# A change to a kernel

A Trainium2 kernel in raw Bass. Each change is traced through the code before it is run; then its result is given, and at the end why.

## The inputs

From the reference program:

~~~python
kernel_name = 'mk_metaformer_d1_conv_nhwc256_8ee2c2'
~~~

The reference program's inputs, by name, type and shape:

~~~text
x: float32 [4, 48, 48, 256]
L0_conv_sin: float32 [48, 48, 32]
L0_conv_cos: float32 [48, 48, 32]
L0_conv_mask: float32 [8, 2304, 2304]
L0_conv_Wq: float32 [256, 256]
L0_conv_bq: float32 [256]
L0_conv_Wk: float32 [256, 256]
L0_conv_bk: float32 [256]
L0_conv_Wv: float32 [256, 256]
L0_conv_bv: float32 [256]
L0_conv_dw_w: float32 [5, 5, 1, 256]
L0_conv_dw_b: float32 [256]
L0_conv_Wo: float32 [256, 256]
L0_conv_bo: float32 [256]
L0_ffn_W_gat: float32 [256, 16]
L0_ffn_att_src: float32 [4, 4]
L0_ffn_att_dst: float32 [4, 4]
L0_ffn_b_gat: float32 [16]
L0_ffn_ln_gamma: float32 [16]
L0_ffn_ln_beta: float32 [16]
L0_ffn_W1: float32 [4, 256, 512]
L0_ffn_b1: float32 [4, 512]
L0_ffn_W2: float32 [4, 512, 256]
L0_ffn_b2: float32 [4, 256]
L0_ffn_edge_index: int32 [2, 1048576]
~~~

## The kernel

This version passes the check below. Parts that the changes do not touch are left out, as marked.

~~~python
from contextlib import ExitStack
import numpy as np
import concourse.bass as bass
from concourse import mybir
F32 = mybir.dt.float32
F16 = mybir.dt.float16
BF16 = mybir.dt.bfloat16
I32 = mybir.dt.int32
I16 = mybir.dt.int16
U32 = mybir.dt.uint32
ALU = mybir.AluOpType
ACT = mybir.ActivationFunctionType
AX = mybir.AxisListType
REDUCE_MAX = bass.bass_isa.ReduceOp.max
B, H, W, C = 4, 48, 48, 256
NH, HD = 8, 32
N = H * W
M = B * N
P = 128
CC = C // P
TG = 3
GT = TG * P
GI = N // GT
# ... lines 24 to 32 stand in the diff
TR = HF + GHD
E = 1048576
EC = E // P
ET = 16
LO, HI = 6, 1536
NTILE = M // P
FC = GF // P
FG = 2
FT = FG * P
NFG = M // FT
# ... lines 43 to 49 left out
HALF = EC // 2
# ... lines 51 to 54 left out
class Steps:
    def __init__(self, eng, sem, start=0):
        self.eng, self.sem, self.start, self.n = eng, sem, start, 0
# ... lines 58 to 61 left out
    def mark(self, ins):
        self.n += 1
        ins.then_inc(self.sem, 1)
    def wait(self):
        self.eng.wait_ge(self.sem, self.start + self.n)
class Space:
    def __init__(self, nc, ctx, tag):
        self.nc, self.ctx, self.tag = nc, ctx, tag
    def sb(self, name, shape, dt=F32):
        return self.ctx.enter_context(self.nc.sbuf_tensor(f"{self.tag}_{name}", shape, dt))
    def ps(self, name, shape, dt=F32):
        return self.ctx.enter_context(self.nc.psum_tensor(f"{self.tag}_{name}", shape, dt))
    def sem(self, name):
        return self.ctx.enter_context(self.nc.semaphore(f"{self.tag}_{name}"))
def make_identity(pool, ident, sem):
    pool.memset(ident[:, :], 0.0).then_inc(sem, 1)
# ... lines 78 to 80 left out
def part_wait(eng, passed):
    eng.sem_inc(passed, 1)
def layernorm_stats(dve, step, x_tiles, stats, mean_var, tiles, passed):
    for t in range(tiles):
        step.mark(dve.bn_stats(stats[:, t, :], x_tiles[:, t, :]))
    step.wait()
    part_wait(dve, passed)
    for t in range(tiles):
        step.mark(dve.bn_aggr(mean_var[:, t, :], stats[:, t, :]))
    step.wait()
def reciprocal_root(dve, step, root, var, tmp, eps):
    step(dve.reciprocal(root[:, :], root[:, :]))
    step(dve.tensor_tensor(tmp[:, :], root[:, :], root[:, :], ALU.mult))
    step(dve.scalar_tensor_tensor(out=tmp[:, :], in0=var, scalar=eps, in1=tmp[:, :], op0=ALU.add, op1=ALU.mult))
    step(dve.tensor_scalar(tmp[:, :], tmp[:, :], -0.5, 1.5, ALU.mult, ALU.add))
# ... lines 96 to 101 stand in the diff
        x_in = [s.sb(f"x_in{i}", [P, TG, C]) for i in range(2)]
        x_norm = [s.sb(f"x_norm{i}", [P, TG, C]) for i in range(2)]
        stats = s.sb("stats", [P, TG, 6])
        mean_var = s.sb("mean_var", [P, TG, 2])
        rstd = s.sb("rstd", [P, TG])
        newton = s.sb("newton", [P, TG])
        ident = s.sb("ident", [P, P])
        xT = [s.sb(f"xT{i}", [P, CC, GT]) for i in range(2)]
        w = [s.sb(f"w{i}", [P, CC, C]) for i in range(5)]
        bias = s.sb("bias", [P, 5, CC])
        bv_row = s.sb("bv_row", [P, C])
        cos = s.sb("cos", [P, N])
        sin = s.sb("sin", [P, N])
# ... lines 115 to 119 left out
        hi = [[s.sb(f"hi{i}{j}", [P, CC, GT], F16) for j in range(2)] for i in range(2)]
        lo = [[s.sb(f"lo{i}{j}", [P, CC, GT], F16) for j in range(2)] for i in range(2)]
# ... lines 122 to 145 left out
        stored = [s.sem(f"stored{i}") for i in range(2)]
        zeroed = s.sem("zeroed")
        dve_s = s.sem("dve_s")
        passed = s.sem("passed")
# ... lines 150 to 157 left out
        def _(sp):
            for i, n in enumerate(["Wq", "Wq_swap", "Wk", "Wk_swap", "Wv"]):
                sp.dma_start(w[i][:, :, :], a[n].rearrange("(k p) n -> p k n", p=P)).then_inc(const_in, 16)
            for i, n in enumerate(["bq", "bq_swap", "bk", "bk_swap", "bv"]):
                sp.dma_start(bias[:, i, :], a[n]).then_inc(const_in, 16)
            sp.dma_start(bv_row[:, :], a["bv_row"].to_broadcast([P, C])).then_inc(const_in, 16)
            sp.dma_start(sign[:, :], a["sign"]).then_inc(const_in, 16)
            for r in range(P // HD):
                sp.dma_start(cos[r * HD:(r + 1) * HD, :], a["cos"]).then_inc(const_in, 16)
                sp.dma_start(sin[r * HD:(r + 1) * HD, :], a["sin"]).then_inc(const_in, 16)
            sp.wait_ge(zeroed, 1)
            pad = scr["v_pad"].rearrange("(m p) b n -> b p m n", p=P)
            for b in range(B):
                for row in (0, H + 2):
                    sp.dma_start(pad[b][:, :, row * W:(row + 2) * W],
                                 zeros[:, None, :].to_broadcast([P, CC, 2 * W])).then_inc(zeroed, 16)
            for g in range(NG):
# ... lines 175 to 178 left out
                sp.dma_start(pad[b][:, :, (gi * GR + 2) * W:(gi * GR + 2) * W + GT], v_chan[par][:, :, :])\
                    .then_inc(stored[par], 16)
                sp.dma_start(scr["v_rows"].rearrange("(g t p) c -> g p t c", t=TG, p=P)[g], v_tok[par][:, :, :])\
                    .then_inc(stored[par], 16)
                for i, name in enumerate(["q_parts", "k_parts"]):
                    dst = scr[name].rearrange("h s n -> (h s) n")[0:2 * C].rearrange("(s m p) n -> s p m n", m=CC, p=P)
                    sp.wait_ge(parts_ok, 2 * g + i + 1)
                    for sl, part in enumerate((hi, lo)):
                        sp.dma_start(dst[sl][:, :, tok:tok + GT], part[i][par][:, :, :]).then_inc(stored[par], 16)
            for par in range(2):
                sp.wait_ge(stored[par], 16 * STORES * NG // 2)
            sp.wait_ge(zeroed, 1 + 16 * 2 * B)
# ... lines 191 to 237 left out
        def _(act):
            def root(g):
                act.wait_ge(stats_ok, g + 1)
                act.activation(rstd[:, :], mean_var[:, :, 1], ACT.Sqrt, bias=eps[:, :]).then_inc(root_ok, 1)
            def take_turned(g):
                act.wait_ge(turn_done, g + 1)
                for m in range(CC):
                    act.activation(xT[g % 2][:, m, :], t_ps[:, m, :GT], ACT.Identity).then_inc(xT_ok, 1)
            act.sem_inc(lin_taken, LINS)
# ... lines 247 to 251 left out
            act.mul(bias[:, 2:4, :], bias[:, 2:4, :], HD ** -0.5).then_inc(act_const, 1)
            act.wait_ge(act_const, 1)
            for g in range(NG):
                par = g % 2
                for n in range(LINS):
# ... lines 257 to 262 left out
                    act.activation(lin[:, wi, m, :], o_ps[:, n % 4, :GT], ACT.Identity, bias=bias[:, wi, m:m + 1],
                                   scale=1.0 if wi < 2 else HD ** -0.5).then_inc(lin_taken, 1)
                if g + 2 < NG:
                    root(g + 2)
                if g >= 2:
                    act.wait_ge(stored[par], 16 * STORES * (g // 2))
                for m in range(CC):
                    act.wait_ge(lin_done, ALL * g + LINS + m + 1)
                    act.activation(v_chan[par][:, m, :], o_ps[:, 4 + m, :GT], ACT.Identity,
                                   bias=bias[:, 4, m:m + 1]).then_inc(chan_taken, 1)
                for n in range(2):
                    act.wait_ge(turned_ok, 2 * g + n + 1)
                    act.activation(hi[n][par][:, :, :], turned[n][:, :, :], ACT.Identity).then_inc(hi_ok, 1)
        @block.vector
        def _(dve):
# ... lines 278 to 280 left out
            def statistics(g):
                dve.wait_ge(x_ready[g % 2], 16 * (g // 2) + 16)
                layernorm_stats(dve, step, x_in[g % 2], stats, mean_var, TG, passed)
                dve.sem_inc(stats_ok, 1)
            def normalise(g):
# ... lines 286 to 294 left out
                dve.sem_inc(x_free, 1)
            def rotate(g, n):
                here = slice(g % GI * GT, (g % GI + 1) * GT)
# ... lines 298 to 304 left out
                dve.tensor_tensor(turned[n][:, :, :], turned[n][:, :, :], tmp[:, :, :],
                                  ALU.add).then_inc(turned_ok, 1)
                dve.wait_ge(turned_ok, 2 * g + n + 1)
                dve.sem_inc(lin_free, 1)
# ... lines 309 to 315 left out
            for g in range(NG):
# ... lines 317 to 323 left out
                if g >= 2:
                    dve.wait_ge(stored[par], 16 * STORES * (g // 2))
                dve.wait_ge(lin_done, ALL * g + ALL - 1)
                dve.tensor_tensor(v_tok[par][:, 0:2, :], o_ps[:, 4, :].rearrange("p (t c) -> p t c", t=2),
                                  bv_row[:, None, :].to_broadcast([P, 2, C]), ALU.add).then_inc(rows_taken, 1)
                dve.wait_ge(lin_done, ALL * g + ALL)
                dve.tensor_tensor(v_tok[par][:, 2, :], o_ps[:, 5, 0:C], bv_row[:, :], ALU.add).then_inc(rows_taken, 1)
                for n in range(2):
                    dve.wait_ge(hi_ok, 2 * g + n + 1)
                    dve.tensor_tensor(lo[n][par][:, :, :], turned[n][:, :, :], hi[n][par][:, :, :],
                                      ALU.subtract).then_inc(parts_ok, 1)
def attend(nc, a, scr):
    WHOLE = (4, 10, 16)
    UC = 9
    KC = N // 3
    EXP_LAG, TURN_LAG, AV_LAG = 4, 15, 4
    SPI = B * UC
    JPU, JPI = JM, B * JM
    ITER = NH * GI
    T_RING, PART_RING = 3, 9
    ctx = ExitStack()
    with ctx:
# ... lines 346 to 369 stand in the diff
        v_in = [s.sem(f"v_in{b}") for b in range(B)]
        mask_in = [s.sem(f"mask_in{t}") for t in range(TG)]
        score_done = s.sem("score_done")
        score_taken = s.sem("score_taken")
        max_ok = s.sem("max_ok")
        exp_ok = s.sem("exp_ok")
        turn_done = s.sem("turn_done")
        hi_ok = s.sem("hi_ok")
        lo_ok = s.sem("lo_ok")
        v_scaled = s.sem("v_scaled")
        v_hi_ok = s.sem("v_hi_ok")
# ... lines 381 to 389 stand in the diff
            if j % JPU in WHOLE:
                eng.wait_ge(hi_ok, it * JPI + j + 1)
            else:
                eng.wait_ge(lo_ok, it * splits(JPI) + splits(j + 1))
        block = ctx.enter_context(nc.Block())
        q_scr, k_scr = (scr[n].rearrange("h s n -> (h s) n")[0:2 * C].rearrange("(s c) n -> s c n", c=C)
                        for n in ("q_parts", "k_parts"))
        def loads(sp, h, g, new_head, first):
            it = h * GI + g
            for b in range(B):
                if b == 3:
                    for t in range(TG):
                        if not first:
                            sp.wait_ge(score_taken, 2 + SPI * it - UC + 3 * t + 3)
                        sp.dma_start(mask[t][:, :], a["mask"].rearrange("h (g t p) m -> h g t p m", t=TG, p=P)[h, g, t])\
                            .then_inc(mask_in[t], 16)
                if not first:
                    sp.wait_ge(score_done, SPI * it - SPI + UC * b + UC)
                for r in range(2):
                    sp.dma_start(q_sb[b][2 * HD * r:2 * HD * (r + 1), :],
                                 q_scr[r:r + 1, bass.ds(h * HD, HD), bass.ds(g * GT + b * N, GT)]
                                 .to_broadcast([2, HD, GT])).then_inc(q_in[b], 16)
                if new_head:
                    for r in range(2):
                        sp.dma_start(k_sb[b][2 * HD * r:2 * HD * (r + 1), :],
                                     k_scr[:, bass.ds(h * HD, HD), b * N:(b + 1) * N]).then_inc(k_in[b], 16)
        def load_v(sp, h):
            for b in range(B):
                if not (isinstance(h, int) and h == 0):
                    sp.wait_ge(v_ok[b], h)
                    part_wait(sp, passed)
# ... lines 421 to 424 left out
        def head(sp, h):
            loads(sp, h, 0, True, isinstance(h, int) and h == 0)
            if isinstance(h, int) and h == 0:
# ... lines 428 to 430 left out
            if not (isinstance(h, int) and h == NH - 1):
                load_v(sp, h + 1)
            with sp.Fori(V_AT, GI) as g:
                loads(sp, h, g, False, False)
        @block.sync
        def _(sp):
            head(sp, 0)
            with sp.Fori(1, NH - 1) as h:
                head(sp, h)
            head(sp, NH - 1)
        @block.gpsimd
# ... lines 442 to 458 stand in the diff
                pool.tensor_scalar(v_rows[b][:, :, :], v_rows[b][:, :, :], V_SCALE, None, ALU.mult).then_inc(v_scaled, 1)
                pool.wait_ge(v_scaled, h * B + b + 1)
                part_wait(pool, passed)
                pool.tensor_copy(v_sb[b][:, :, 0:HD], v_rows[b][:, :, :]).then_inc(v_hi_ok, 1)
                for i, j in enumerate(WHOLE):
# ... lines 464 to 473 stand in the diff
                    for b in range(B):
                        unit(h, g, b)
                for b in range(B):
                    unit(h, GI - 1, b)
                    parts_of_v(h + 1, b)
            with pool.Fori(0, GI) as g:
# ... lines 480 to 501 stand in the diff
            for k in ks:
                b, c = k // UC, k % UC
                if not (static and it >= ITER):
                    t, part = c // 3, c % 3
                    if c == 0:
                        pe.wait_ge(q_in[b], it * 32 + 32)
                        pe.wait_ge(k_in[b], h * 32 + 32)
                    pe.wait_ge(score_taken, it * SPI + k + 1)
                    for c0, n in ((0, 512), (512, KC - 512)):
                        last = pe.matmul(score_ps[k % 2][:, c0:c0 + n], q_sb[b][:, t * P:(t + 1) * P],
                                         k_sb[b][:, part * KC + c0:part * KC + c0 + n], start=True, stop=True)
                    last.then_inc(score_done, 1)
                for jj in range(2):
                    j = 2 * (k - TURN_LAG) + jj
                    if not (static and not 0 <= it * JPI + j < ITER * JPI):
                        tb, tj = j // JPU % B, j % JPU
                        if tj == 0:
                            pe.wait_ge(exp_ok, it * SPI + (j // JPU) * UC + UC)
                        if not (static and it * JPI + j < T_RING):
                            wait_chunk(pe, it, j - T_RING)
# ... lines 522 to 530 left out
        DRAIN = range(0, TURN_LAG + (AV_LAG + 1) // 2)
        @block.tensor
        def _(pe):
            pe.sem_inc(turn_done, JPI)
            pe.sem_inc(av_done, PART_RING)
            pe.wait_ge(ident_ok, 2)
            pe_steps(pe, 0, 0, True, 0, range(SPI))
            with pe.Fori(1, GI) as g:
                pe_steps(pe, 0, g, False, g, range(SPI))
            with pe.Fori(1, NH) as h:
                pe_steps(pe, h, 0, True, h * GI, range(SPI))
                with pe.Fori(1, GI) as g:
                    pe_steps(pe, h, g, False, h * GI + g, range(SPI))
            pe_steps(pe, NH, 0, True, ITER, DRAIN)
        def act_steps(act, it, ks):
            static = isinstance(it, int)
            for k in ks:
                e = k - EXP_LAG
                if not (static and not 0 <= it * SPI + e < ITER * SPI):
                    b, c = e // UC % B, e % UC
                    t, part = c // 3, c % 3
# ... lines 552 to 558 stand in the diff
                        tj = j % JPU
# ... lines 560 to 573 stand in the diff
            with act.Fori(1, ITER) as it:
                act_steps(act, it, range(SPI))
            act_steps(act, ITER, DRAIN)
        def dve_steps(dve, it, ks):
            static = isinstance(it, int)
            for k in ks:
                b, c = k // UC, k % UC
                if not (static and it >= ITER):
                    t, part = c // 3, c % 3
                    if b == 0 and part == 0:
                        dve.wait_ge(mask_in[t], it * 16 + 16)
                    dve.wait_ge(score_done, it * SPI + k + 1)
                    dve.wait_ge(turn_done, it * JPI + b * JPU + (part + 1) * JPU // 3)
# ... lines 587 to 620 stand in the diff
    def columns(q):
        off = q % 5 - 2
        here = slice(max(0, -off), W - max(0, off))
        return here, slice(here.start + off, here.stop + off)
# ... lines 625 to 632 stand in the diff
        yT = [s.sb(f"yT{i}", [P, CC, GT]) for i in range(2)]
        x2 = [s.sb(f"x2{i}", [P, TG, C]) for i in range(2)]
        x_norm = s.sb("x_norm", [P, TG, C])
        tT = [s.sb(f"tT{i}", [P, CC, GT]) for i in range(2)]
        node = [s.sb(f"node{i}", [P, TG, HF + 2 * GHD]) for i in range(2)]
        prod = s.sb("prod", [P, 2, TG, HF])
        stats = s.sb("stats", [P, TG, 6])
# ... lines 640 to 643 left out
        ident = s.sb("ident", [P, P])
        diag = s.sb("diag", [P, CC, NP, P])
        taps = s.sb("taps", [P, CC, TAPS])
        dw_b = s.sb("dw_b", [P, CC])
        wo = s.sb("wo", [P, CC, C])
        bo_row = s.sb("bo_row", [P, C])
        w_gat = s.sb("w_gat", [P, CC, HF])
        att_rows = s.sb("att_rows", [P, 2, HF])
        conv_ps = [s.ps(f"conv{m}", [P, 512]) for m in range(CC)]
        o_ps = s.ps("o_ps", [P, 4, C])
        t_ps = s.ps("t_ps", [P, CC, 512])
        h_ps = s.ps("h_ps", [P, TG, HF])
        ident_ok = s.sem("ident_ok")
        const_in = s.sem("const_in")
# ... lines 658 to 665 stand in the diff
        conv_done = s.sem("conv_done")
        yT_ok = s.sem("yT_ok")
        o_done = s.sem("o_done")
        x2_ok = s.sem("x2_ok")
        stats_ok = s.sem("stats_ok")
        root_ok = s.sem("root_ok")
        norm_ok = s.sem("norm_ok")
        turn_done = s.sem("turn_done")
        tT_ok = s.sem("tT_ok")
        h_done = s.sem("h_done")
        node_ok = s.sem("node_ok")
        stored = [s.sem(f"stored{i}") for i in range(2)]
        dve_s = s.sem("dve_s")
        passed = s.sem("passed")
        NCONST = 8
        x_v = a["x"].rearrange("(g t p) c -> g p t c", t=TG, p=P)
# ... lines 682 to 687 stand in the diff
            sp.dma_start(taps[:, :, :], a["dw_w"]).then_inc(const_in, 16)
            sp.dma_start(dw_b[:, :], a["dw_b"]).then_inc(const_in, 16)
            sp.dma_start(wo[:, :, :], a["Wo"].rearrange("(k p) n -> p k n", p=P)).then_inc(const_in, 16)
            sp.dma_start(bo_row[:, :], a["bo_row"].to_broadcast([P, C])).then_inc(const_in, 16)
            sp.dma_start(w_gat[:, :, :], a["W_gat"].rearrange("(k p) n -> p k n", p=P)).then_inc(const_in, 16)
# ... lines 693 to 711 stand in the diff
            with sp.Fori(0, B) as b:
                with sp.Fori(0, GI // 2) as gp:
                    for par in range(2):
                        sp.wait_ge(in_free, b * GI + gp * 2 + par + 1)
                        load(b, gp * 2 + par, b * GI + gp * 2 + par, par)
            sp.wait_ge(in_free, NG + 1)
            load(0, 0, 0, 0)
        @block.gpsimd
        def _(pool):
            make_identity(pool, ident, ident_ok)
            pool.wait_ge(const_in, 16 * NCONST)
            with pool.Fori(0, NG // 2) as i:
                for par in range(2):
# ... lines 725 to 728 left out
                    pool.tensor_tensor(x_res[par][:, :, :], x_res[par][:, :, :],
                                       bo_row[:, None, :].to_broadcast([P, TG, C]), ALU.add).then_inc(x_res_ok, 1)
# ... lines 731 to 738 left out
        def _(act):
            def turn(g, par):
                act.wait_ge(turn_done, g + 1)
                for m in range(CC):
                    act.activation(tT[par][:, m, :], t_ps[:, m, :GT], ACT.Identity).then_inc(tT_ok, 1)
                act.wait_ge(tT_ok, 2 * g + 2)
                act.dma_start(tT_v[:, :, bass.ds(g * GT, GT)], tT[par][:, :, :]).then_inc(stored[par], 16)
            def store_nodes(g, par):
                act.wait_ge(node_ok, g + 1)
                act.dma_start(node_v[g], node[par][:, :, :]).then_inc(stored[par], 16)
            def one(g, i, par, first):
# ... lines 750 to 752 left out
                act.dma_start(x2_v[g], x2[par][:, :, :]).then_inc(stored[par], 16)
                act.wait_ge(stats_ok, g + 1)
                act.activation(rstd[:, :], mean_var[:, :, 1], ACT.Sqrt, bias=eps[:, :]).then_inc(root_ok, 1)
                if not first:
                    store_nodes(g - 1, 1 - par)
            def close():
                turn(NG - 1, 1)
                store_nodes(NG - 1, 1)
            pairs(act, one, close)
            for par in range(2):
                act.wait_ge(stored[par], 48 * NG // 2)
# ... lines 764 to 777 stand in the diff
                for t in range(TG):
                    for m in range(CC):
                        last = pe.transpose(t_ps[:, m, t * P:(t + 1) * P], x_norm[:, t, m * P:(m + 1) * P], ident[:, :])
                last.then_inc(turn_done, 1)
                pe.wait_ge(tT_ok, 2 * g + 2)
                for t in range(TG):
# ... lines 784 to 787 left out
            def one(g, i, par, first):
                pe.wait_ge(yT_ok, 2 * g + 2)
                if not first:
                    pe.wait_ge(x2_ok, g)
                for t in range(TG):
                    for k in range(CC):
                        last = pe.matmul(o_ps[:, t, :], yT[par][:, k, t * P:(t + 1) * P], wo[:, k, :],
# ... lines 795 to 799 left out
            pe.wait_ge(const_ok, 1)
            pe.wait_ge(const_in, 16 * NCONST)
            conv(0, 0, 0)
            pairs(pe, one, lambda: turn(NG - 1, 1))
        @block.vector
        def _(dve):
# ... lines 806 to 814 stand in the diff
                for n, q in enumerate(PE_TAPS):
                    last = dve.tensor_scalar(diag[:, m, n, :], ident[:, :], taps[:, m, q:q + 1], None, ALU.mult)
            last.then_inc(const_ok, 1)
            def add_taps(par, taps_of):
                for q in taps_of:
                    for m in range(CC):
                        view = win[par][:, m, :].rearrange("p (r w) -> p r w", w=W)
                        here, there = columns(q)
                        sums = acc[:, m, :].rearrange("p (r w) -> p r w", w=W)
                        step(dve.scalar_tensor_tensor(out=sums[:, :, here], in0=view[:, q // 5:q // 5 + GR, there],
                                                      scalar=taps[:, m, q:q + 1], in1=sums[:, :, here],
# ... lines 826 to 842 stand in the diff
                dve.wait_ge(h_done, g + 1)
                dve.tensor_copy(node[par][:, :, 0:HF], h_ps[:, :, :])
                for k in range(2):
                    step(dve.tensor_tensor(prod[:, k, :, :], h_ps[:, :, :],
                                           att_rows[:, k, None, :].to_broadcast([P, TG, HF]), ALU.mult))
                for k in range(2):
                    last = dve.tensor_reduce(node[par][:, :, HF + k * GHD:HF + (k + 1) * GHD],
                                             prod[:, k, :, :].rearrange("p t (h x) -> p t h x", x=NX), AX.X, ALU.add)
                last.then_inc(node_ok, 1)
            begin_mix(0, 0)
# ... lines 853 to 859 stand in the diff
                dve.wait_ge(o_done, g + 1)
                dve.wait_ge(x_res_ok, g + 1)
                if not (isinstance(i, int) and i == 0):
                    dve.wait_ge(stored[par], 48 * i)
                dve.tensor_tensor(x2[par][:, :, :], o_ps[:, 0:TG, :], x_res[par][:, :, :], ALU.add).then_inc(x2_ok, 1)
                dve.wait_ge(x2_ok, g + 1)
                dve.sem_inc(x_free, 1)
                layernorm_stats(dve, step, x2[par], stats, mean_var, TG, passed)
                dve.sem_inc(stats_ok, 1)
# ... lines 869 to 884 left out
def combine(nc, scr, out):
# ... lines 886 to 901 left out
    for name, shape in (("last_keys", (P, LAST_COLS)),):
        scr[name] = nc.dram_tensor(f"scr_{name}", shape, I32, kind="Internal").ap()
    ctx = ExitStack()
    with ctx:
# ... lines 906 to 909 left out
        kind, way, moves = (move_space[:, i * EC:(i + 1) * EC] for i in range(3))
# ... lines 911 to 917 left out
        def carve(space, at, *dims):
            size = int(np.prod(dims))
            names = " ".join(f"d{k}" for k in range(len(dims)))
            view = space[:, at:at + size]
            if len(dims) > 1:
                view = view.rearrange(f"p ({names}) -> p {names}", **{f"d{k}": d for k, d in enumerate(dims)})
# ... lines 924 to 930 left out
        for i in range(B_RING):
            view, at = carve(halves, at, HI)
            one_hi.append(view)
        for i in range(L_RING):
            view, at = carve(halves, at, ET, P)
            at_p.append(view)
            view, at = carve(halves, at, ET, NTILE)
# ... lines 938 to 941 left out
        for i in range(RING):
            view, at = carve(floats, at, NX, FG, C)
            y_all.append(view)
            view, at = carve(floats, at, FG, C)
# ... lines 946 to 948 left out
        for i in range(2):
            view, at = carve(words, at, NTILE, HF)
            work.append(view)
        sums, at = carve(words, at, NTILE, TR)
# ... lines 953 to 974 left out
        lo = s.sb("lo", [P, ET])
        hi = s.sb("hi", [P, ET])
# ... lines 977 to 982 left out
        part = [s.sb(f"part{i}", [P, ET, TR], F16) for i in range(3)]
# ... lines 984 to 996 left out
        ident = s.sb("ident", [P, P])
# ... lines 998 to 1005 left out
        acc = s.ps("acc", [P, 3, 512])
# ... lines 1007 to 1009 left out
        turn_ps = [acc[:, n, :] for n in range(3)]
# ... lines 1011 to 1023 left out
        passed = s.sem("passed")
# ... lines 1025 to 1045 left out
        evac_ok = s.sem("evac_ok")
# ... lines 1047 to 1090 left out
        def _(sp):
            sp.dma_start(nodes[:, :, :], scr["nodes"].rearrange("(t p) f -> p t f", p=P)).then_inc(const_in, 16)
            for dst, n in ((b_gat, "b_gat"), (gamma, "ln_gamma"), (beta, "ln_beta")):
                sp.dma_start(dst[:, :], a[n].to_broadcast([P, HF])).then_inc(const_in, 16)
            sp.dma_start(eps[:, :], a["ln_eps"].to_broadcast([P, 1])).then_inc(const_in, 16)
# ... lines 1096 to 1100 left out
            def load_group(g, slot):
                sp.wait_ge(h_done, NX * 2 * (g + 1))
                sp.dma_start(tT[slot][:, :, :],
                             scr["tT"].rearrange("(m p) n -> p m n", p=P)[:, :, bass.ds(g * FT, FT)]).then_inc(t_in[slot], 16)
# ... lines 1105 to 1112 left out
            for x in range(NX):
                sp.dma_start(w2[:, x, :, :], a["W2"][x].rearrange("(k p) c -> p k c", p=P)).then_inc(weights_in, 16)
                sp.dma_start(b2_row[:, x, :], a["b2"][x:x + 1, :].to_broadcast([P, C])).then_inc(weights_in, 16)
            for i in range(2):
                sp.sem_inc(y_stored[i], 16)
# ... lines 1118 to 1142 left out
            for g in range(G_PACK + G_EDGE, NFG):
# ... lines 1144 to 1147 left out
                if g == NFG - 2:
                    sp.wait_ge(evac_ok, 1)
# ... lines 1150 to 1156 left out
        def _(pool):
# ... lines 1158 to 1175 left out
            def body(c, slot):
                for par in range(2):
                    pool.wait_ge(decoded, 2 * c + par + 1)
                    pool.wait_ge(weight_ok, 2 * c + par + 1)
                    part_wait(pool, passed)
# ... lines 1181 to 1189 left out
        def _(act):
            act.wait_ge(exp_in, 1)
            act.sem_inc(gelu_ok, 2)
            act.activation(loops[:, :, HF:], work[0][:, :, 0:GHD], ACT.Exp)
            act.activation(last_val[:, :, HF:], work[1][:, :, 0:GHD], ACT.Exp).then_inc(exp_out, 1)
# ... lines 1195 to 1198 left out
            def gelu(g, e):
                act.wait_ge(y_done, 1 + g * NX + e)
                for h in range(2):
                    act.wait_ge(h_done, 2 * NX * 2 + (g * NX + e) * 2 + h + 1)
                    for c in range(2):
                        last = act.activation(hidden[e % 2][:, 2 * h + c, :], h_ps[:, h, c, :], ACT.Gelu,
                                              bias=b1[:, e, 2 * h + c:2 * h + c + 1])
# ... lines 1206 to 1210 left out
            def body(c, slot):
                for par in range(2):
                    act.wait_ge(logit_ok, 2 * c + par + 1)
                    act.activation(val[:, :, HF:], logit[:, :, :], ACT.Exp).then_inc(exp_out, 1)
# ... lines 1215 to 1230 left out
            act.activation(small[2][:, :], small[1][:, :], ACT.Sqrt, bias=eps[:, :]).then_inc(root_out, 1)
# ... lines 1232 to 1234 left out
            act.activation(gates[:, :, :], score[:, :, :], ACT.Exp).then_inc(root_out, 1)
# ... lines 1236 to 1241 left out
        def _(pe):
            pe.sem_inc(h_done, 2 * NX * 2)
            pe.sem_inc(y_done, 2)
# ... lines 1245 to 1309 left out
            for n in range(3):
                pe.matmul(acc[:AROWS, n, :], zeros[:, 0:AROWS], zeros[:, :], start=False, stop=True,
                          skip_group_check=True)
            pe.matmul(times_ps[:, 0:NTILE], zeros[:, 0:P], zeros[:, 0:NTILE], start=False, stop=True,
                      skip_group_check=True).then_inc(acc_done, 1)
# ... lines 1315 to 1318 left out
            pe.wait_ge(evac_ok, 1)
# ... lines 1320 to 1334 left out
        def _(dve):
            step = Steps(dve, dve_s)
            def take_output(g, e):
                dve.wait_ge(y_stored[e % 2], 16 + 16 * (g * (NX // 2) + e // 2))
                dve.wait_ge(y_done, 2 + g * NX + e + 1)
                dve.tensor_tensor(y[e % 2][:, :, :], y_ps[e % 2][:, :, :],
                                  b2_row[:, e, None, :].to_broadcast([P, FG, C]), ALU.add).then_inc(y_taken, 1)
# ... lines 1342 to 1352 left out
            dve.tensor_reduce(peak[:, :], src_logit.rearrange("p t h -> p h t"), AX.X, ALU.max).then_inc(peak_ok, 1)
# ... lines 1354 to 1364 left out
            dve.sem_inc(table_ok, 1)
# ... lines 1366 to 1369 left out
            dve.sem_inc(exp_in, 1)
# ... lines 1371 to 1375 left out
            dve.sem_inc(limit_ok, 1)
            dve.wait_ge(weights_in, 16 * NWEIGHTS)
            dve.sem_inc(y_taken, 2)
# ... lines 1379 to 1382 left out
            dve.sem_inc(wide_ok, 1)
# ... lines 1384 to 1390 left out
            dve.sem_inc(weight_ok, 2)
            take_output(0, 2)
            take_output(0, 3)
            def indices(i, par):
# ... lines 1395 to 1397 left out
                dve.sem_inc(keys_free, 1)
# ... lines 1399 to 1432 left out
            def process(n, i, par, parts, dt, g):
# ... lines 1434 to 1449 left out
                whole = val
                for k in range(parts - 1):
# ... lines 1452 to 1455 left out
                    whole = rest
# ... lines 1457 to 1503 left out
            def shift(rows, d, half):
                end = min(HALF * (half + 1), EC - d)
                here, there = slice(HALF * half, end), slice(HALF * half + d, end + d)
# ... lines 1507 to 1665 left out
def metaformer(nc, a, out):
# ... lines 1667 to 1675 left out
    scr = {n: nc.dram_tensor(f"scr_{n}", shape, dt, kind="Internal").ap() for n, (shape, dt) in shapes.items()}
# ... lines 1677 to 1694 left out
~~~

## The check

Each version is built for the chip and then run in the instruction-level simulator with its race detector on. The run must end, and the outputs must be finite and agree with the reference within bounds. A version can fail by a data race, a semaphore race, a deadlock, NaN or inf, wrong values, a read of memory that it has not written, or a refusal by the build. The simulator fills memory that was never written with NaN and refuses most reads of bytes that still belong to an earlier tile.

## Change 1, to the kernel above

~~~diff
--- before.py
+++ after.py
@@ -24,9 +24,9 @@
 NG = M // GT
 GR = GT // W
 PH, PW = H + 4, W + 4
-VS = 3 * HD
+VS = 2 * HD + 1
 V_SCALE = 64.0
-P_SHIFT = 14 * float(np.log(2.0))
+P_SCALE = float(1 << 14)
 JM = N // P
 NX, GF, GHD = 4, 512, 4
 HF = GHD * NX
@@ -96,6 +96,7 @@
     step(dve.tensor_tensor(root[:, :], root[:, :], tmp[:, :], ALU.mult))
 def project_and_pack(nc, a, scr):
     scr["v_rows"] = nc.dram_tensor("scr_v_rows", (M, C), F32, kind="Internal").ap()
+    scr["att_rows"] = nc.dram_tensor("scr_att_rows", (M, C), F32, kind="Internal").ap()
     ctx = ExitStack()
     with ctx:
         s = Space(nc, ctx, "qkv")
@@ -346,24 +347,26 @@
         s = Space(nc, ctx, "att")
         q_sb = [s.sb(f"q{b}", [P, GT], F16) for b in range(B)]
         k_sb = [s.sb(f"k{b}", [P, N], F16) for b in range(B)]
-        v_sb = [s.sb(f"v{b}", [P, JM, VS], F16) for b in range(B)]
+        v_sb = [s.sb(f"v{b}", [P, JM, VS + 1], F16) for b in range(B)]
         mask = [s.sb(f"mask{t}", [P, N]) for t in range(TG)]
         prob = [s.sb(f"prob{b}", [P, TG, N]) for b in range(B)]
         row_max = [s.sb(f"row_max{i}", [P, TG, 3]) for i in range(2)]
         neg_max = [s.sb(f"neg_max{i}", [P, TG]) for i in range(2)]
-        shift = s.sb("shift", [P, 3])
-        junk = s.sb("junk", [P, 3])
         pair = [s.sb(f"pair{i}", [P, 2 * GT], F16) for i in range(PART_RING)]
         hi = [p[:, 0:GT] for p in pair]
         lo = [p[:, GT:] for p in pair]
         whole = [p[:, :].bitcast(F32) for p in pair]
         v_rows = [s.sb(f"v_rows{b}", [P, JM, HD]) for b in range(B)]
-        v_whole = [s.sb(f"v_whole{b}", [P, len(WHOLE), VS]) for b in range(B)]
-        out_sb = [s.sb(f"out{i}", [VS, GT]) for i in range(2)]
+        v_whole = [s.sb(f"v_whole{b}", [P, len(WHOLE), HD + 1]) for b in range(B)]
+        out_sb = [s.sb(f"out{i}", [P, TG, VS]) for i in range(2)]
+        over = [s.sb(f"over{i}", [P, TG]) for i in range(2)]
+        out_sum = s.sb("out_sum", [P, TG, HD])
+        att_sb = [s.sb(f"att{i}", [P, TG, HD]) for i in range(2)]
         ident = s.sb("ident", [P, P])
         score_ps = [s.ps(f"score{i}", [P, 1024]) for i in range(2)]
         turn_ps = [s.ps(f"turn{i}", [P, 512]) for i in range(T_RING)]
-        out_ps = s.ps("out_ps", [P, 512])
+        out_bank = s.ps("out_ps", [P, 512])
+        out_ps = [out_bank[:, i * 256:i * 256 + TG * VS].rearrange("p (t v) -> p t v", v=VS) for i in range(2)]
         ident_ok = s.sem("ident_ok")
         q_in = [s.sem(f"q_in{b}") for b in range(B)]
         k_in = [s.sem(f"k_in{b}") for b in range(B)]
@@ -381,9 +384,12 @@
         v_ok = [s.sem(f"v_ok{b}") for b in range(B)]
         av_done = s.sem("av_done")
         evac_ok = s.sem("evac_ok")
+        joined = s.sem("joined")
+        over_ok = s.sem("over_ok")
+        att_ok = s.sem("att_ok")
         stored = [s.sem(f"stored{i}") for i in range(2)]
-        shift_ok = s.sem("shift_ok")
         passed = s.sem("passed")
+        OVER_AT = 6
         def splits(j):
             return j // JPU * (JPU - len(WHOLE)) + sum(1 for k in range(j % JPU) if k not in WHOLE)
         def wait_chunk(eng, it, j):
@@ -442,17 +448,27 @@
         def _(pool):
             make_identity(pool, ident, ident_ok)
             for b in range(B):
-                pool.memset(v_whole[b][:, :, HD:2 * HD], 0.0)
-                pool.memset(v_whole[b][:, :, 2 * HD:], 1.0)
+                pool.memset(v_whole[b][:, :, HD:], V_SCALE)
+                pool.memset(v_sb[b][:, :, HD:HD + 1], V_SCALE)
+            att_v = scr["att_rows"].rearrange("(b g t p) (h d) -> b g h p t d", b=B, t=TG, p=P, d=HD)
             def unit(h, g, b):
                 u = (h * GI + g) * B + b
                 pool.wait_ge(evac_ok, u + 1)
-                dst = scr["att"].rearrange("k (h d) n -> h k d n", d=HD)
-                for k in range(2):
-                    pool.dma_start(dst[h, k, :, bass.ds(g * GT + b * N, GT)],
-                                   out_sb[b % 2][k * HD:(k + 1) * HD, :]).then_inc(stored[b % 2], 16)
-                pool.dma_start(scr["att_sum"][bass.ds(h, 1), bass.ds(g * GT + b * N, GT)],
-                               out_sb[b % 2][2 * HD:2 * HD + 1, :]).then_inc(stored[b % 2], 16)
+                part_wait(pool, passed)
+                pool.tensor_tensor(out_sum[:, :, :], out_sb[b % 2][:, :, 0:HD], out_sb[b % 2][:, :, HD + 1:], ALU.add)\
+                    .then_inc(joined, 1)
+                pool.wait_ge(stored[b % 2], 16 * ((h * GI + g) * (B // 2) + b // 2))
+                part_wait(pool, passed)
+                pool.wait_ge(joined, u + 1)
+                part_wait(pool, passed)
+                pool.wait_ge(over_ok, u + 1)
+                part_wait(pool, passed)
+                pool.tensor_tensor(att_sb[b % 2][:, :, :], out_sum[:, :, :],
+                                   over[b % 2][:, :, None].to_broadcast([P, TG, HD]), ALU.mult)\
+                    .then_inc(att_ok, 1)
+                pool.wait_ge(att_ok, u + 1)
+                part_wait(pool, passed)
+                pool.dma_start(att_v[b, g, h], att_sb[b % 2][:, :, :]).then_inc(stored[b % 2], 16)
             def parts_of_v(h, b):
                 pool.wait_ge(v_in[b], h * 16 + 16)
                 part_wait(pool, passed)
@@ -464,10 +480,9 @@
                     pool.tensor_copy(v_whole[b][:, i, 0:HD], v_rows[b][:, j, :])
                 pool.wait_ge(v_hi_ok, h * B + b + 1)
                 part_wait(pool, passed)
-                pool.tensor_tensor(v_sb[b][:, :, HD:2 * HD], v_rows[b][:, :, :], v_sb[b][:, :, 0:HD], ALU.subtract)\
+                pool.tensor_tensor(v_sb[b][:, :, HD + 1:VS], v_rows[b][:, :, :], v_sb[b][:, :, 0:HD], ALU.subtract)\
                     .then_inc(v_ok[b], 1)
             for b in range(B):
-                pool.memset(v_sb[b][:, :, 2 * HD:], 1.0)
                 parts_of_v(0, b)
             with pool.Fori(0, NH - 1) as h:
                 with pool.Fori(0, GI - 1) as g:
@@ -480,22 +495,26 @@
                 for b in range(B):
                     unit(NH - 1, g, b)
             for i in range(2):
-                pool.wait_ge(stored[i], 48 * ITER * B // 2)
+                pool.wait_ge(stored[i], 16 * ITER * B // 2)
         def multiply(pe, h, new_head, it, j):
             ab, aj = j // JPU % B, j % JPU
             if aj == 0:
                 if not (new_head and j < 0 and isinstance(h, int) and h == 0):
                     pe.wait_ge(v_ok[ab], h + (0 if new_head and j < 0 else 1))
-                if not (isinstance(it, int) and it * B + j // JPU == 0):
-                    pe.wait_ge(evac_ok, it * B + j // JPU)
+                if not (isinstance(it, int) and it * B + j // JPU <= 1):
+                    pe.wait_ge(evac_ok, it * B + j // JPU - 1)
             wait_chunk(pe, it, j)
             if aj in WHOLE:
-                last = pe.matmul(out_ps[:VS, :GT], v_whole[ab][:, WHOLE.index(aj), :],
-                                 whole[aj % PART_RING], start=(aj == 0), stop=(aj == JPU - 1))
+                for t in range(TG):
+                    last = pe.matmul(out_ps[ab % 2][:, t, 0:HD + 1], whole[aj % PART_RING][:, t * P:(t + 1) * P],
+                                     v_whole[ab][:, WHOLE.index(aj), :], start=False, stop=False,
+                                     skip_group_check=True)
             else:
                 for part in (hi, lo):
-                    last = pe.matmul(out_ps[:VS, :GT], v_sb[ab][:, aj, :], part[aj % PART_RING],
-                                     start=(aj == 0 and part is hi), stop=(aj == JPU - 1 and part is lo))
+                    for t in range(TG):
+                        last = pe.matmul(out_ps[ab % 2][:, t, :], part[aj % PART_RING][:, t * P:(t + 1) * P],
+                                         v_sb[ab][:, aj, 0:VS], start=(aj == 0 and part is hi and t == 0),
+                                         stop=(aj == JPU - 1 and part is lo and t == TG - 1), skip_group_check=True)
             last.then_inc(av_done, 1)
         def pe_steps(pe, h, g, new_head, it, ks):
             static = isinstance(it, int)
@@ -552,7 +571,8 @@
                     if part == 0:
                         act.wait_ge(max_ok, it * B * TG + e // 3 + 1)
                     span = prob[b][:, t, part * KC:(part + 1) * KC]
-                    act.activation(span, span, ACT.Exp, bias=neg_max[b % 2][:, t:t + 1]).then_inc(exp_ok, 1)
+                    act.activation(span, span, ACT.Exp, bias=neg_max[b % 2][:, t:t + 1], scale=-1.0)\
+                        .then_inc(exp_ok, 1)
                 for jj in range(2):
                     j = 2 * (k - TURN_LAG) + jj
                     if not (static and not 0 <= it * JPI + j < ITER * JPI + AV_LAG):
@@ -560,14 +580,15 @@
                         if not (static and not 0 <= it * JPI + j < ITER * JPI):
                             act.wait_ge(turn_done, JPI + it * JPI + j + 1)
                             part = (whole if tj in WHOLE else hi)[tj % PART_RING]
-                            act.activation(part[:, :], turn_ps[tj % T_RING][:, :GT], ACT.Identity)\
+                            act.activation(part[:, :], turn_ps[tj % T_RING][:, :GT], ACT.Identity, scale=P_SCALE)\
                                 .then_inc(hi_ok, 1)
                         if tj == AV_LAG - 1 and not (static and it * JPI + j < JPU):
                             u = j // JPU - 1
                             ub = u % B
                             act.wait_ge(av_done, PART_RING + it * JPI + (u + 1) * JPU)
-                            act.wait_ge(stored[ub % 2], 48 * (it * 2 + u // 2))
-                            act.activation(out_sb[ub % 2][:, :], out_ps[:VS, :GT], ACT.Identity).then_inc(evac_ok, 1)
+                            if not (static and it * B + u < 2):
+                                act.wait_ge(att_ok, it * B + u - 1)
+                            act.activation(out_sb[ub % 2][:, :, :], out_ps[ub % 2], ACT.Identity).then_inc(evac_ok, 1)
         @block.scalar
         def _(act):
             act_steps(act, 0, range(SPI))
@@ -587,34 +608,38 @@
                     part_wait(dve, passed)
                     dve.tensor_tensor_reduce(out=prob[b][:, t, part * KC:(part + 1) * KC],
                                              in0=score_ps[k % 2][:, :KC], in1=mask[t][:, part * KC:(part + 1) * KC],
-                                             scale=1.0, scalar=-3e38, op0=ALU.add, op1=ALU.max,
+                                             scale=-1.0, scalar=3e38, op0=ALU.add, op1=ALU.min,
                                              accum_out=row_max[b % 2][:, t, part:part + 1]).then_inc(score_taken, 1)
-                    if part == 2:
-                        dve.wait_ge(score_taken, 2 + it * SPI + k + 1)
-                        part_wait(dve, passed)
-                        dve.tensor_tensor_reduce(out=junk[:, :], in0=row_max[b % 2][:, t, :], in1=shift[:, :],
-                                                 scale=-1.0, scalar=3e38, op0=ALU.add, op1=ALU.min,
-                                                 accum_out=neg_max[b % 2][:, t:t + 1]).then_inc(max_ok, 1)
+                if c % 3 == 0 and not (static and it * SPI + k == 0):
+                    rb, rt = (k - 1) // UC % B, (k - 1) % UC // 3
+                    dve.wait_ge(score_taken, 2 + it * SPI + k)
+                    part_wait(dve, passed)
+                    dve.tensor_reduce(neg_max[rb % 2][:, rt:rt + 1], row_max[rb % 2][:, rt, :], AX.X, ALU.min)\
+                        .then_inc(max_ok, 1)
                 for jj in range(2):
                     j = 2 * (k - TURN_LAG) + jj
                     if not (static and not 0 <= it * JPI + j < ITER * JPI) and j % JPU not in WHOLE:
                         tj = j % JPU
                         dve.wait_ge(hi_ok, it * JPI + j + 1)
-                        dve.tensor_tensor(lo[tj % PART_RING][:, :], turn_ps[tj % T_RING][:, :GT],
-                                          hi[tj % PART_RING][:, :], ALU.subtract).then_inc(lo_ok, 1)
+                        dve.scalar_tensor_tensor(out=lo[tj % PART_RING][:, :], in0=turn_ps[tj % T_RING][:, :GT],
+                                                 scalar=P_SCALE, in1=hi[tj % PART_RING][:, :], op0=ALU.mult,
+                                                 op1=ALU.subtract).then_inc(lo_ok, 1)
+                    if j % JPU == OVER_AT and not (static and not JPU <= it * JPI + j < (ITER + 1) * JPI):
+                        u = j // JPU - 1
+                        dve.wait_ge(evac_ok, it * B + u + 1)
+                        part_wait(dve, passed)
+                        dve.reciprocal(over[u % 2][:, :], out_sb[u % 2][:, :, HD]).then_inc(over_ok, 1)
         @block.vector
         def _(dve):
             dve.sem_inc(score_taken, 2)
-            dve.memset(shift[:, :], -P_SHIFT).then_inc(shift_ok, 1)
-            dve.wait_ge(shift_ok, 1)
             dve_steps(dve, 0, range(SPI))
             with dve.Fori(1, ITER) as it:
                 dve_steps(dve, it, range(SPI))
             dve_steps(dve, ITER, DRAIN)
 def mix_and_normalise(nc, a, scr):
     TAPS = 25
-    PE_TAPS = [17] + [q for q in range(13, TAPS) if q != 17]
-    DVE_TAPS = list(range(13))
+    PE_TAPS = [17] + [q for q in range(14, TAPS) if q != 17]
+    DVE_TAPS = [2] + [q for q in range(14) if q != 2]
     EARLY = 3
     WIN = (GR + 4) * W
     NP = len(PE_TAPS)
@@ -625,8 +650,7 @@
     ctx = ExitStack()
     with ctx:
         s = Space(nc, ctx, "mix")
-        att = [s.sb(f"att{i}", [P, 3, CC, GT]) for i in range(2)]
-        denom = s.sb("denom", [P, NH * M // P])
+        att = [s.sb(f"att{i}", [P, TG, C]) for i in range(2)]
         win = [s.sb(f"win{i}", [P, CC, WIN]) for i in range(2)]
         x_res = [s.sb(f"x_res{i}", [P, TG, C]) for i in range(2)]
         acc = s.sb("acc", [P, CC, GT])
@@ -658,8 +682,6 @@
         const_ok = s.sem("const_ok")
         in_ready = [s.sem(f"in_ready{i}") for i in range(2)]
         in_free = s.sem("in_free")
-        denom_in = s.sem("denom_in")
-        denom_ok = s.sem("denom_ok")
         x_ready = s.sem("x_ready")
         x_free = s.sem("x_free")
         x_res_ok = s.sem("x_res_ok")
@@ -682,6 +704,7 @@
         x2_v = scr["x2"].rearrange("(g t p) c -> g p t c", t=TG, p=P)
         node_v = scr["nodes"].rearrange("(g t p) f -> g p t f", t=TG, p=P)
         tT_v = scr["tT"].rearrange("(m p) n -> p m n", p=P)
+        att_v = scr["att_rows"].rearrange("(g t p) c -> g p t c", t=TG, p=P)
         block = ctx.enter_context(nc.Block())
         @block.sync
         def _(sp):
@@ -693,19 +716,8 @@
             sp.dma_start(att_rows[:, 0, :], a["att_src"].to_broadcast([P, HF])).then_inc(const_in, 16)
             sp.dma_start(att_rows[:, 1, :], a["att_dst"].to_broadcast([P, HF])).then_inc(const_in, 16)
             sp.dma_start(eps[:, :], a["ln_eps"].to_broadcast([P, 1])).then_inc(const_in, 16)
-            sp.dma_start(denom[:, :], scr["att_sum"].rearrange("h (q n) -> (h q) n", q=P // NH)).then_inc(denom_in, 16)
-            sp.wait_ge(denom_ok, 1)
-            sp.dma_start(scr["denom"].rearrange("h (q n) -> (h q) n", q=P // NH), denom[:, :]).then_inc(denom_in, 16)
-            sp.wait_ge(denom_in, 32)
             def load(b, gi, g, par):
-                for k in range(2):
-                    sp.dma_start(att[par][:, k, :, :],
-                                 scr["att"].rearrange("k (m p) n -> k p m n", p=P)[k, :, :, bass.ds(g * GT, GT)])\
-                        .then_inc(in_ready[par], 16)
-                for m in range(CC):
-                    sp.dma_start(att[par][:, 2, m, :],
-                                 scr["denom"].rearrange("(m h) n -> m h n", m=CC)[m, :, None, bass.ds(g * GT, GT)]
-                                 .to_broadcast([P // HD, HD, GT])).then_inc(in_ready[par], 16)
+                sp.dma_start(att[par][:, :, :], att_v[g]).then_inc(in_ready[par], 16)
                 sp.dma_start(win[par][:, :, :],
                              scr["v_pad"].rearrange("(m p) b n -> b p m n", p=P)[b, :, :, bass.ds(gi * (GR * W), WIN)])\
                     .then_inc(in_ready[par], 16)
@@ -764,14 +776,17 @@
         @block.tensor
         def _(pe):
             def conv(g, i, par):
-                pe.wait_ge(in_ready[par], 80 * i + 80)
+                pe.wait_ge(in_ready[par], 32 * i + 32)
                 for m in range(CC):
                     view = win[par][:, m, :].rearrange("p (r w) -> p r w", w=W)
                     sums = conv_ps[m][:, :GT].rearrange("p (r w) -> p r w", w=W)
                     for n, q in enumerate(PE_TAPS):
                         here, there = columns(q)
-                        last = pe.matmul(sums[:, :, here], diag[:, m, n, :], view[:, q // 5:q // 5 + GR, there],
-                                         start=(n == 0), stop=(n == NP - 1), skip_group_check=True)
+                        pe.matmul(sums[:, :, here], diag[:, m, n, :], view[:, q // 5:q // 5 + GR, there],
+                                  start=(n == 0), stop=False, skip_group_check=True)
+                    for t in range(TG):
+                        last = pe.matmul(conv_ps[m][:, t * P:(t + 1) * P], att[par][:, t, m * P:(m + 1) * P],
+                                         ident[:, :], start=False, stop=(t == TG - 1), skip_group_check=True)
                 last.then_inc(conv_done, 1)
             def turn(g, par):
                 pe.wait_ge(norm_ok, g + 1)
@@ -806,9 +821,6 @@
             step = Steps(dve, dve_s)
             dve.sem_inc(in_free, 2)
             dve.sem_inc(x_free, 2)
-            dve.wait_ge(denom_in, 16)
-            step(dve.reciprocal(denom[:, :], denom[:, :]))
-            dve.sem_inc(denom_ok, 1)
             dve.wait_ge(const_in, 16 * NCONST)
             dve.wait_ge(ident_ok, 2)
             for m in range(CC):
@@ -826,17 +838,19 @@
                                                       op0=ALU.mult, op1=ALU.add), lag=1)
                 step.wait()
             def begin_mix(i, par):
-                dve.wait_ge(in_ready[par], 80 * i + 80)
-                step(dve.tensor_tensor(att[par][:, 0, :, :], att[par][:, 0, :, :], att[par][:, 1, :, :], ALU.add))
-                step(dve.scalar_tensor_tensor(out=acc[:, :, :], in0=att[par][:, 0, :, :], scalar=1.0 / V_SCALE,
-                                              in1=att[par][:, 2, :, :], op0=ALU.mult, op1=ALU.mult))
-                add_taps(par, DVE_TAPS[:EARLY])
+                dve.wait_ge(in_ready[par], 32 * i + 32)
+                part_wait(dve, passed)
+                q = DVE_TAPS[0]
+                for m in range(CC):
+                    step.mark(dve.tensor_scalar(acc[:, m, :], win[par][:, m, q // 5 * W:q // 5 * W + GT],
+                                                taps[:, m, q:q + 1], dw_b[:, m:m + 1], ALU.mult, ALU.add))
+                step.wait()
+                add_taps(par, DVE_TAPS[1:EARLY])
             def end_mix(g, par):
                 add_taps(par, DVE_TAPS[EARLY:])
                 dve.wait_ge(conv_done, g + 1)
                 for m in range(CC):
-                    dve.scalar_tensor_tensor(out=yT[par][:, m, :], in0=conv_ps[m][:, :GT], scalar=dw_b[:, m:m + 1],
-                                             in1=acc[:, m, :], op0=ALU.add, op1=ALU.add).then_inc(yT_ok, 1)
+                    dve.tensor_tensor(yT[par][:, m, :], conv_ps[m][:, :GT], acc[:, m, :], ALU.add).then_inc(yT_ok, 1)
                 dve.wait_ge(yT_ok, 2 * g + 2)
                 dve.sem_inc(in_free, 1)
             def features(g, par):
@@ -853,7 +867,7 @@
             end_mix(0, 0)
             MIX = step.n
             FEATURES = 2
-            PER = (MIX - 1) + 2 * TG + 5 + FEATURES
+            PER = MIX + 2 * TG + 5 + FEATURES
             def one(g, i, par, first):
                 step.start, step.n = MIX + g * PER - (0 if first else FEATURES), 0
                 begin_mix(i + par, 1 - par)
~~~

### Trace

1. Hunks in order.
- Constants: VS goes from 96 to 65, and P_SCALE = 16384 replaces the shift.
- `att_rows` becomes a DRAM tensor (M, C).
- attend buffers: `v_sb` [P,18,66], `v_whole` [P,3,33], `out_sb` [P,3,65], new `over`, `out_sum`, `att_sb`. `out_ps` becomes two views of one 512-column tensor.
- Semaphores: `joined`, `over_ok`, `att_ok` arrive, `shift_ok` leaves, `OVER_AT = 6` is new.
- Pool: `unit` joins halves, scales and stores once.
- PE: `multiply` swaps operands and waits one unit less on `evac_ok`.
- ACT: exp with scale -1, scaled chunk copies, evacuation waits on `att_ok`.
- DVE: negated scores with min, a deferred `tensor_reduce`, a scaled `lo`, and a reciprocal into `over`.
- mix: `att` row-major, `denom` removed, attention added through the PE, tap 2 as initialiser, waits 80 to 32, PER changed.

2. Numbers: N=2304, GT=384, GI=6, B=4, JPU=18, JPI=72, SPI=36, ITER=48. Units total 192 and scores total 1728. `DRAIN = range(0, 15 + 5 // 2)` = range(0, 17) is printed and not altered.

3. Layout of v. Columns 0..31 hold the high part, 32 holds V_SCALE and 33..64 the low part. `v_sb[:, :, HD + 1:VS]` is 32 wide and `v_sb[ab][:, aj, 0:VS]` reads 65, so spare column 65 is never read by it. `v_whole[:, :, HD:]` is one column of 64. The two memsets precede `parts_of_v(0, b)` and its final `v_ok` increment on Pool. Column 32 sums to 64·ΣP, while v is scaled by 64, so multiplying by the reciprocal removes both. Values agree.

4. Accumulation in `multiply`. Chunk 0 is not in WHOLE; its first matmul (hi, t=0) has start=True and clears the bits of the bank. t=1 and t=2 find clear bits and overwrite, and lo then adds. WHOLE chunks 4, 10, 16 add to columns 0..32 only. Chunk 17 has the stop. Could unit U+1's start spoil unit U's sums? PE issues U+1 after the last matmul of U, and the clear touches bits, not data. Sums stay intact.

5. Does the bank sharing collide? Each view spans 195 columns, at 0 and 256: 2 KiB in all, one bank. PE for unit U waits `evac_ok >= U - 1`, which covers unit U-2 only. After `av_done` for unit U, ACT reads view U%2 while PE may start chunk 0 of U+1, whose hi and lo were made earlier. Nothing printed orders that matmul after the ACT read. The Trainium skill's PSUM page says TensorE writing and ScalarE reading one bank × quadrant collide even at disjoint columns. This is a real hazard on the schedule; whether the detector reports disjoint bytes is not shown.

6. Score sign. The removed code formed -(max + shift) with scale=-1 after the add, so the new output is -(s+mask) and min gives -max. `activation(..., scale=-1.0, bias=neg_max)` gives exp(s - max). P ≤ 1, times 16384 fits fp16, and `lo` uses the same factor. Sound.

7. The deferred reduction: `if c % 3 == 0 and not (static and it * SPI + k == 0)`. Its indentation matches `for jj in range(2)`, outside `if not (static and it >= ITER)`.
- it=0, k=3: rb=0, rt=0, wait `score_taken >= 5`. Two initial plus scores 0..2 gives 5. Met.
- it=1, k=0: wait 2+36=38, rb=3, rt=2. Met.
- it=48, k=0: wait 2+1728=1730, exactly the final total. Met, and this supplies the 576th `max_ok`.
- it=48, k=3: wait 2+1728+3=1733.

8. Can `score_taken` reach 1733? Printed increments are `dve.sem_inc(score_taken, 2)` and one per score operation. Those operations stand behind `not (static and it >= ITER)`, so none occur in the drain. The total is 1730, and DVE would itself have to issue anything further of that kind. DVE waits at k=3 of the drain for ever. The guard excludes only product 0, while 48*36+3=1731 passes it.

9. Would the rest of the pipeline release anyway? DVE drain work at k≥3 includes `lo` for j=2(k-15)+jj: k=3 gives j=-24. With DVE stopped, `lo_ok` for later chunks does not come, so PE `wait_chunk` and then ACT's `turn_done` wait also stop.

10. The reciprocal at `j % JPU == OVER_AT`. it=0: j runs -30..41, and the guard `JPU <= ...` leaves j=24, u=0. A middle trip takes j=-30, -12, 6, 24: units 4it-3 to 4it. it=48: k ends at 16, so j ends at 3, leaving j=-30 and -12, units 189 and 190. Unit 191 needs j=6, hence k=18, beyond DRAIN. Total `over_ok` would be 191 while Pool's last `unit` waits `over_ok >= 192`. This is a second, independent hang, present even without step 7's.

11. Reuse of `out_sb` and `over`. ACT waits `att_ok >= U - 1` before writing unit U; that is unit U-2's multiply, after its `joined` and `over` reads. DVE writes `over` after `evac_ok >= U + 1`, hence after the same multiply. `out_sum` is rewritten after Pool waited `att_ok` for the previous unit. Ordered.

12. Stores and mix. Pool stores once per unit; before unit U it waits 16 times the earlier stores of that parity, and the final wait is 16*96. In mix, two loads per group give 32, matching `32 * i + 32`. The PE adds att by identity into conv columns t*128..; conv tap 17 (offset 0 columns) starts first and covers all 384. Tap 2 has column offset 0 too, so `acc` is fully initialised. `begin_mix` has two marks where two steps stood, with 2 early taps replacing 3. The former PER carried -1 for the one-time denominator step, now removed, so MIX fits.

13. Weighing. The bank overlap in step 5 is real but depends on timing and on what the detector counts. The waits for 1733 and for 192 are arithmetically unreachable on every schedule. The run is expected to stop at the end of attention with DVE, then PE, ACT and Pool waiting. A bank conflict reported earlier is the main alternative.

Verdict before the run: it deadlocks (chance of passing: 3 in 100).

### Result

The version failed with a data race.

~~~text
PsumBankConflict: PSUM bank conflict (core 0): PE WRITE(att_out_ps) and the earlier Activation READ(att_out_ps) both use PSUM bank 7, partitions 0-31, and nothing orders them: the earlier instruction is Activation instruction #406 and engine PE is only synchronized with Activation instructions through #404.
Prior Instruction I-9061 : ACT Activation wait:S[att_av_done]>=27 out=[dt.float32@att_out0_set:[[195, 128], [1, 195]]] in=[dt.float32@att_out_ps_set:[[512, 128], [1, 195]], 0, 1, 0] func=ActivationFunctionType.Identity  update:S[att_evac_ok]++1
Current Instruction I-5022 :  PE Matmult wait:S[att_lo_ok]>=16 out=[dt.float32@att_out_ps_set+256:[[512, 128], [1, 65]]] in=[dt.float16@att_v1_set:[[1188, 128], [1, 65]], dt.float16@att_pair0_set:[[768, 128], [1, 128]]] start_tensor_calc=True stop_tensor_calc=False tile_size=(128, 128) tile_position=(0, 0) 
~~~

## Trying a fix

Step 5 found it: `av_done >= 27` is unit 0's evacuation, while PE starts unit 1 at `out_ps+256` in the same bank 7, because `evac_ok` was relaxed by one unit. The patch restores that wait and mends the drain faults of steps 8 and 10.

~~~diff
--- before.py
+++ after.py
@@ -502,6 +502,6 @@
                 if not (new_head and j < 0 and isinstance(h, int) and h == 0):
                     pe.wait_ge(v_ok[ab], h + (0 if new_head and j < 0 else 1))
-                if not (isinstance(it, int) and it * B + j // JPU <= 1):
-                    pe.wait_ge(evac_ok, it * B + j // JPU - 1)
+                if not (isinstance(it, int) and it * B + j // JPU == 0):
+                    pe.wait_ge(evac_ok, it * B + j // JPU)
             wait_chunk(pe, it, j)
             if aj in WHOLE:
@@ -611,5 +611,5 @@
                                              scale=-1.0, scalar=3e38, op0=ALU.add, op1=ALU.min,
                                              accum_out=row_max[b % 2][:, t, part:part + 1]).then_inc(score_taken, 1)
-                if c % 3 == 0 and not (static and it * SPI + k == 0):
+                if c % 3 == 0 and not (static and not 0 < it * SPI + k <= ITER * SPI):
                     rb, rt = (k - 1) // UC % B, (k - 1) % UC // 3
                     dve.wait_ge(score_taken, 2 + it * SPI + k)
@@ -636,5 +636,5 @@
             with dve.Fori(1, ITER) as it:
                 dve_steps(dve, it, range(SPI))
-            dve_steps(dve, ITER, DRAIN)
+            dve_steps(dve, ITER, range(0, TURN_LAG + OVER_AT // 2 + 1))
 def mix_and_normalise(nc, a, scr):
     TAPS = 25
~~~

PE now starts unit U only after ACT has read unit U-1, so the bank has one user. The deferred minimum ends at product 1728, giving 576 `max_ok`. DVE alone drains to k=18, reaching j=6 and the 192nd `over_ok`; scores and `lo` stay guarded there. The evacuation's `att_ok` wait looks one unit behind, so no cycle appears. The remaining risk is a hidden fault in the Pool joins or the rewritten mixing stage, which the run had not reached. Chance of passing: 79 in 100.

The patched version passed the check.

The pass confirms the three edits together; none was run alone, and the patched version was not run on a chip. The restored wait cures the bank fault and gives up overlap between one unit's first matmuls and the previous unit's evacuation, so the second view of `out_ps` no longer buys any. The forecast's "one unit behind" is wrong: before evacuating unit U, ACT needs U-1 `att_ok` increments, the last from unit U-2.

## Why change 1 failed

Two engines must not touch one PSUM bank × quadrant without an order between them, even at disjoint columns. The rule stands in the message and on the Trainium skill's page on PSUM. Before the change, `pe.wait_ge(evac_ok, it * B + j // JPU)` kept PE out of the bank until the previous unit had been read. Overlap on a chip raises `PSUM_COLLISION` and can spoil the read, so a chip is exposed too.

The trace in hindsight. Step 5 found the pair and the missing order, then left it open: "whether the detector reports disjoint bytes is not shown". The rule that it cites goes by bank × quadrant, disjoint columns included.

Step 13 ranked it below the hangs as something that "depends on timing". A race detector asks whether anything orders the pair, and nothing does. The pair belongs to units 0 and 1, in iteration 0, while both hangs sit in the drain at it=48, so the conflict is met first.

The hang arithmetic recounts correctly, but no run showed either hang. The patched version has neither: its guard stops the deferred minimum at product 1728, and its longer DVE drain reaches k=18, hence j=6.

To carry over. When a change double-buffers a PSUM accumulator and relaxes the wait for its evacuation, check that the halves lie in different banks, or at least in different quadrants of one bank. Then rank an unordered pair by where it first occurs in the run, ahead of a hang that only arises in the drain.
